# A change to a kernel

A Trainium2 kernel in raw Bass. Each change is traced through the code before it is run; then its result is given, and at the end why.

## The inputs

From the reference program:

~~~python
kernel_name = 'mk_adaln_d1_jaxref_r8_e9f245'
_drawn_inputs = setup_inputs
def setup_inputs(seed: int=0):
    np.random.seed(seed)
    _w = jnp.asarray
    def _L0_attn_setup():
        import jax, jax.numpy as jnp
        import numpy as np
        B, T, D, H = (2, 256, 128, 16)
        DH = D // H
        key = jax.random.key(seed)
        k1, k2, k3 = jax.random.split(key, 3)
        x = jax.random.normal(k1, (B, T, D), dtype=jnp.float32)
        Wqkv = jax.random.normal(k2, (D, 3 * D), dtype=jnp.float32) * (1.0 / np.sqrt(D))
        Wproj = jax.random.normal(k3, (D, D), dtype=jnp.float32) * (1.0 / np.sqrt(D))
        return {'x': x, 'Wqkv': Wqkv, 'Wproj': Wproj}
    _L0_attn_in = _L0_attn_setup()
    def _L0_ffn_setup():
        import jax, jax.numpy as jnp
        import numpy as np
        B, T, D, DFF, E = (4, 256, 128, 512, 8)
        key = jax.random.key(seed)
        ks = jax.random.split(key, 4)
        s_in = 1.0 / np.sqrt(D)
        s_ff = 1.0 / np.sqrt(DFF)
        return {'x': jax.random.normal(ks[0], (B, T, D), dtype=jnp.float32), 'gate_W': jax.random.normal(ks[1], (D, E), dtype=jnp.float32) * s_in, 'gate_b': jnp.zeros((E,), dtype=jnp.float32), 'W1': jax.random.normal(ks[2], (E, D, DFF), dtype=jnp.float32) * s_in, 'b1': jnp.zeros((E, DFF), dtype=jnp.float32), 'W2': jax.random.normal(ks[3], (E, DFF, D), dtype=jnp.float32) * s_ff, 'b2': jnp.zeros((E, D), dtype=jnp.float32)}
    _L0_ffn_in = _L0_ffn_setup()
    _L0_c = _w((lambda *s: np.random.randn(*s).astype(np.float32) * 0.05)(16, 128))
    _L0_wmod = _w((lambda *s: np.random.randn(*s).astype(np.float32) * 0.05)(128, 6 * 128) * 128 ** (-0.5))
    _d = {'L0_attn_x': _L0_attn_in['x'], 'L0_attn_Wqkv': _L0_attn_in['Wqkv'], 'L0_attn_Wproj': _L0_attn_in['Wproj'], 'L0_ffn_gate_W': _L0_ffn_in['gate_W'], 'L0_ffn_gate_b': _L0_ffn_in['gate_b'], 'L0_ffn_W1': _L0_ffn_in['W1'], 'L0_ffn_b1': _L0_ffn_in['b1'], 'L0_ffn_W2': _L0_ffn_in['W2'], 'L0_ffn_b2': _L0_ffn_in['b2'], 'L0_c': _L0_c, 'L0_wmod': _L0_wmod}
    _x0 = _d['L0_attn_x']
    _d['L0_attn_x'] = jax.random.normal(jax.random.fold_in(jax.random.key(seed), 1), (16, 512, 128), dtype=_x0.dtype)
    del _x0
    return _d
def setup_inputs(seed=0):
    import zlib
    import numpy as np
    out = dict(_drawn_inputs(seed))
    spreads = {'L0_ffn_gate_b': (0.0, 0.1), 'L0_ffn_b1': (0.0, 0.483), 'L0_ffn_b2': (0.0, 0.333)}
    factors = {}
    for name, (base, spread) in spreads.items():
        noise = np.random.default_rng([zlib.crc32(name.encode()), seed]).standard_normal(out[name].shape)
        drawn = base * np.exp(spread * noise) if base else spread * noise
        out[name] = jnp.asarray(drawn.astype(out[name].dtype))
    for name, factor in factors.items():
        out[name] = (out[name] * factor).astype(out[name].dtype)
    return out
~~~

## The kernel

This version passes the check below. Parts that the changes do not touch are left out, as marked.

~~~python
from contextlib import ExitStack
import concourse.bass as bass
from concourse import mybir
ALU = mybir.AluOpType
ACT = mybir.ActivationFunctionType
F32 = mybir.dt.float32
BF16 = mybir.dt.bfloat16
I32 = mybir.dt.int32
U32 = mybir.dt.uint32
AX_X = mybir.AxisListType.X
P = 128
PARTS = 3
NEG = -1e30
BANK = 512
EPS = 1e-5
SLOTS = 40
GROUP_SLOTS = 10
PE_XT, PE_Q, PE_K, PE_V = 8, 11, 16, 17
PE_AT, PE_PROJ, PE_H2T, PE_LOGIT, PE_LOGIT_T, PE_RANK = 14, 19, 31, 33, 35, 38
PE_MAX_T = (29, 6)
PV_SLOTS = (4, 6, 8, 9)
def block_kernel(nc, x, Wqkv, Wproj, gate_W, gate_b, W1, b1, W2, b2, c, wmod, out):
    NB, T, D = x.shape
    E = gate_W.shape[1]
    DFF = W1.shape[2]
    H = 16
    DH = D // H
    NT = T // P
    NG = H // 4
    N = NB * T
    SCALE = float(DH) ** -0.5
    ROWS = PARTS * PARTS * DH
    ROWS_MAX = ROWS + PARTS
    CAP = N + P
    SPARE = E * CAP
    RW = 388
    IDX = 3 * D
    TILES = N // P + E
    FC = DFF // P
    RING = 8
    NO_TOKEN = float(2 * N)
    assert T == BANK and D == P and NT == 4 and NG == 4 and NB % 2 == 0 and NB >= 8 and TILES % RING == 0
    parts_d = nc.dram_tensor("parts_d", [2, PARTS, DH, H, T], BF16).ap()
    mod_d = nc.dram_tensor("mod_d", [NB, 4, D], F32).ap()
    rows_d = nc.dram_tensor("rows_d", [E * CAP + P, RW], F32).ap()
    b1_d = nc.dram_tensor("b1_d", [PARTS, E * DFF], BF16).ap()
    b2_d = nc.dram_tensor("b2_d", [PARTS, E * D], BF16).ap()
    ctx = ExitStack()
    with ctx:
        def sb(name, shape, dt=F32):
            return ctx.enter_context(nc.sbuf_tensor(name, shape, dt))
        def psum(name, shape, dt=F32):
            return ctx.enter_context(nc.psum_tensor(name, shape, dt))
        def sem(name):
            return ctx.enter_context(nc.semaphore(name))
# ... lines 56 to 63 left out
        before = sb("before", [P, P], BF16)
# ... lines 65 to 73 left out
        half = sb("half", [P, NT])
# ... lines 75 to 84 left out
        NBIAS = (E * DFF + E * D) // P
# ... lines 86 to 103 left out
        HH = H // 2
# ... lines 105 to 168 left out
        names = """passed const_done ident_done gate_w_zero w_loaded c_loaded c_exp_done silu_done cT_ready cT_done
            modps_ready modn_done modT_ready modT_done modout_done mod_stored bias_loaded bias_step
            bias_stored bias_rows_loaded stacks_ones vaug_ones pv_zero setup_dve
            pad_done wffn_loaded""".split()
        names += """x_loaded ln1_stat ln1_mv rstd1_add rstd1_done xhat_done xT_ready hT_done qk_ready qk_copied
            r1_done qm_done ql_done v_ready v_copied""".split()
        names += """sn_ready sn_read rmax_done neg_hi neg_rest neg_mid neg_done maxT_ready neg_copied
            """.split()
        names += """st_ready exp_done masked pv_ready pv_copied pvT_ready rsum_done pvn_done""".split()
        names += """res_loaded wpg_done aT_ready aT_copied proj_ready x1_done ln2_stat ln2_mv rstd2_add rstd2_done
            xhat2_done h2m_done h2_done h2T_ready h2T_copied lgT_ready lgT_copied lg_ready lg_read lmax_done
            first_done fmax_done onehot_done rank_ready posm_done posm_sel pos_done base_done pos_u_done idx_moved
# ... lines 181 to 183 left out
        S = {n: sem(n) for n in names}
# ... lines 185 to 190 left out
        def after(eng, name, per, b, k):
            s = S[name] if isinstance(name, str) else name
            v = per * b + k
            if isinstance(v, int) and v <= 0:
                return
            eng.wait_ge(s, v)
        def stand(eng):
            eng.sem_inc(S["passed"], 1)
        def after_scatter(eng, b, par):
            after(eng, scattered[par], 32, b - par, 64)
        STACK_DMAS = 4
        block = ctx.enter_context(nc.Block())
        def steps(eng, step):
            for s in range(6):
                step(s, s % 2, s < NB, 1 <= s <= NB, s >= 2, s >= 3)
            with eng.Fori(3, NB // 2) as i:
                step(2 * i, 0, True, True, True, True)
                step(2 * i + 1, 1, True, True, True, True)
            for s in range(NB, NB + 3):
                step(s, s % 2, False, s <= NB, s <= NB + 1, True)
        @block.sync
        def _(sp):
# ... lines 213 to 235 left out
            sp.wait_ge(S["mod_stored"], 16)
            def step(s, p, qkv, mx, soft, close):
                b = s
                if not isinstance(s, int) or s + 1 < NB:
# ... lines 240 to 243 left out
                if soft:
                    load_max(s - 2, p, 1)
                if qkv:
                    for i in range(2):
                        for g in range(NG):
                            after(sp, stack_loaded[g], 16 * STACK_DMAS, b - 1, 16 * STACK_DMAS) if i == 0 else None
                        after(sp, "ql_done", 2, b, i + 1)
                        for j in range(PARTS):
# ... lines 252 to 255 left out
                for g in range(NG):
                    if g == NG - 1 and mx:
                            load_max(s - 1, 1 - p, 0)
                    if qkv:
                        after(sp, "st_ready", SLOTS, b - 2, GROUP_SLOTS * (g + 1))
                        q_d = parts_d[0].rearrange("i d h n -> (i d) (h n)")[:, 4 * g * T:4 * (g + 1) * T]
# ... lines 262 to 283 left out
            def load_max(b, par, half):
                after(sp, "neg_copied", 2, b, half + 1)
                sp.dma_start(qst[par][ROWS:ROWS_MAX, HH * half:HH * (half + 1), :], neg_T[:, :])\
                    .then_inc(max_loaded[half], 16)
            def xt_d(b):
                return x[b].rearrange("(t p) d -> p t d", p=P)
            def mod_row(b):
                return mod_d[b]
            sp.dma_start(w1[:, :].rearrange("p (e f) -> p e f", e=E), W1.rearrange("e p f -> p e f"))\
                .then_inc(S["wffn_loaded"], 16)
# ... lines 294 to 311 left out
            def load(k, r):
                if not isinstance(k, int):
                    after(sp, "y_done", 1, k, 1 - RING)
                    after(sp, "idx_done", 1, k, 1 - RING)
                row = sp.value_load(t_row_i[0:1, bass.ds(k, 1)], min_val=0, max_val=SPARE)
                sp.dma_start(rows[r], rows_d[bass.ds(row, P), :]).then_inc(row_loaded[r], 16)
# ... lines 318 to 323 left out
        def _(pool):
# ... lines 325 to 367 left out
            def rstd(mv, var, r, add, done, b):
                g.tensor_tensor(var[:, :], mv[:, :, 1], eps[:, :], op=ALU.add).then_inc(S[add], 1)
                after(pool, add, 1, b, 1)
                g.tensor_tensor(r[:, :], var[:, :], half[:, :], op=ALU.pow).then_inc(S[done], 1)
            def split(b, i):
                after(pool, "qk_copied", 4, b, 2 * i + 2)
                g.tensor_tensor(qk_r[:, i, :], qk_f[:, i, :], qk_parts[:, i, 0, :], op=ALU.subtract)\
                    .then_inc(S["r1_done"], 1)
            def split_last(b, i):
                after(pool, "qm_done", 2, b, i + 1)
                g.tensor_tensor(qk_parts[:, i, 2, :], qk_r[:, i, :], qk_parts[:, i, 1, :], op=ALU.subtract)\
                    .then_inc(S["ql_done"], 1)
            def mask(b, pair):
                after(pool, "exp_done", SLOTS, b, 5 * (pair + 1))
                stand(pool)
                v = probs[pair // 2 % 2][:, 5 * (pair % 2):5 * (pair % 2) + 5, :]
                for blocks, n in ((v[:, 0:4:2, 0:P], (2, 1)),
                                  (v[:, 1:5:2, 0:2 * P].rearrange("p a (b n) -> p a b n", b=2), (2, 2)),
                                  (v[:, 4, :].rearrange("p (a n) -> p a n", a=2)[:, :, 0:P], (2, 1))):
                    pat = [[0, n[0]], [0, n[1]], [1, P]] if n[1] > 1 else [[0, n[0]], [1, P]]
                    last = g.affine_select(out=blocks, in_=blocks, compare_op=ALU.is_ge, fill=0.0, base=0,
                                           pattern=pat, channel_multiplier=-1)
                last.then_inc(S["masked"], 1)
            def step(s, p, qkv, mx, soft, close):
                for q in range(SLOTS):
                    if soft and q % 5 == 1 and q > 1:
                        mask(s - 2, q // 5 - 1)
                    if qkv and q == 2:
                        after(pool, "ln1_mv", NT, s, NT)
                        after(pool, "xhat_done", NT, s - 1, NT)
                        rstd(mv1, var1, rstd1, "rstd1_add", "rstd1_done", s)
                    if close and q == 3:
                        b = s - 3
                        after(pool, "res_loaded", 48, b, 48)
                        after(pool, "proj_ready", 1, b - 1, 1)
                        g.tensor_tensor(wpg[:, :], wproj[:, :], modb[:, 1 - p, 0, :], op=ALU.mult)\
                            .then_inc(S["wpg_done"], 1)
                        after_scatter(pool, b - 2, 1 - p)
                        stand(pool)
                        col = pack[1 - p][:, :, IDX:IDX + 1]
                        g.tensor_scalar(col, col, float(2 * T), None, op0=ALU.add).then_inc(S["idx_moved"], 1)
                    if qkv and q == PE_Q + 3:
                        split(s, 0)
                    if qkv and q == PE_Q + 5:
                        split_last(s, 0)
                    if qkv and q == PE_K + 3:
                        split(s, 1)
                    if qkv and q == PE_K + 5:
                        split_last(s, 1)
                    if close and q == PE_PROJ + 5:
                        after(pool, "ln2_mv", NT, s - 3, NT)
                        after(pool, "xhat2_done", NT, s - 4, NT)
                        rstd(mv2, var2, rstd2, "rstd2_add", "rstd2_done", s - 3)
                    if close and q == PE_PROJ + 8:
                        b = s - 3
                        mb = modb[:, 1 - p, :, :]
                        after(pool, "xhat2_done", NT, b, NT)
                        g.tensor_tensor(h2m[:, :, :], xhat2[:, :, :],
                                        mb[:, 1, :].unsqueeze(1).to_broadcast([P, NT, D]), op=ALU.mult)\
                            .then_inc(S["h2m_done"], 1)
                        after(pool, "h2m_done", 1, b, 1)
                        g.tensor_tensor(pack[1 - p][:, :, 0:D], h2m[:, :, :],
                                        mb[:, 2, :].unsqueeze(1).to_broadcast([P, NT, D]), op=ALU.add)\
                            .then_inc(S["h2_done"], 1)
                if soft:
                    mask(s - 2, 7)
                if close:
                    b = s - 3
                    after(pool, "pos_u_done", 1, b, 1)
# ... lines 437 to 440 left out
                    for t in range(NT):
                        g.indirect_dma_start(
                            out=rows_d, out_offset=bass.IndirectOffsetOnAxis(ap=pos_u[:, 1 - p, t:t + 1], axis=0),
                            in_=pack[1 - p][:, t, :], in_offset=None, bounds_check=E * CAP - 1, oob_is_err=False)\
                            .then_inc(scattered[1 - p], 16)
            steps(pool, step)
            def store(k, r, n):
                after(pool, row_loaded[r], 16, n, 16)
                after(pool, out_stored[r], 16, n - 1, 16)
                stand(pool)
                g.tensor_copy(idx_u[:, r:r + 1], rows[r][:, IDX:IDX + 1]).then_inc(S["idx_done"], 1)
                pool.wait_ge(S["idx_done"], k + 1)
                pool.wait_ge(S["y_done"], k + 1)
                stand(pool)
                g.indirect_dma_start(
                    out=out.rearrange("b t d -> (b t) d"),
                    out_offset=bass.IndirectOffsetOnAxis(ap=idx_u[:, r:r + 1], axis=0),
                    in_=y_b[r], in_offset=None, bounds_check=N - 1, oob_is_err=False).then_inc(out_stored[r], 16)
            for r in range(RING):
                store(r, r, 0)
# ... lines 461 to 466 left out
        def _(act):
# ... lines 468 to 471 left out
            def copy_out(dst, src, name):
                a.activation(dst, src, ACT.Copy).then_inc(S[name], 1)
            def exp(b, q):
                gr = q // GROUP_SLOTS
                if q % GROUP_SLOTS == 0:
                    after(act, "pv_ready", NG, b, gr - 1)
                after(act, "st_ready", SLOTS, b, q + 1)
                a.activation(probs[gr % 2][:, q % GROUP_SLOTS, :], st_ps[:, q % 2, :], ACT.Exp, scale=SCALE)\
                    .then_inc(S["exp_done"], 1)
            def pv_copy(b, gr):
                after(act, "pv_ready", NG, b, gr + 1)
                after(act, "pvT_ready", NG, b, gr - 1)
                copy_out(pvs[:, gr % 2, :], pv_ps[:, :], "pv_copied")
            def step(s, p, qkv, mx, soft, close):
                for q in range(SLOTS):
                    if close and q == 0:
                        pv_copy(s - 3, 2)
                    if close and q == 10:
                        pv_copy(s - 3, 3)
                    if soft and q == 20:
                        pv_copy(s - 2, 0)
                    if soft and q == 30:
                        pv_copy(s - 2, 1)
                    if qkv and q == PE_XT + 1:
                        after(act, "xT_ready", 1, s, 1)
                        after(act, "v_ready", 1, s - 2, 1)
                        a.activation(hT[:, p, :], m0_ps[:, :], ACT.Identity, bias=modT[:, 0, bass.ds(s, 1)],
                                     scale=modT[:, 1, bass.ds(s, 1)]).then_inc(S["hT_done"], 1)
                    for i, at in ((0, PE_Q + 1), (1, PE_K + 1)):
                        if qkv and q == at:
                            after(act, "qk_ready", 2, s, i + 1)
                            copy_out(qk_f[:, i, :], m0_ps[:, :], "qk_copied")
                        if qkv and q == at + 1:
                            after(act, parts_stored[i], 16 * PARTS, s - 1, 16 * PARTS)
                            copy_out(qk_parts[:, i, 0, :], m0_ps[:, :], "qk_copied")
                    if mx and q == PE_V + 2:
                        b = s - 1
                        after(act, "v_ready", 1, b, 1)
                        after(act, "pv_ready", NG, b - 2, NG)
                        a.activation(vaug[1 - p][:, :, :, 0:DH],
                                     m1_ps[:, :].rearrange("p (t h d) -> p t h d", t=NT, h=H), ACT.Copy)\
                            .then_inc(S["v_copied"], 1)
                    for half, there, b in ((0, mx, s - 1), (1, soft, s - 2)):
                        if there and q == PE_MAX_T[half] + 1 + (half == 0):
                            after(act, "maxT_ready", 2, b, half + 1)
                            after(act, max_loaded[1 - half], 16, b - (1 - half), 16)
                            copy_out(neg_T[:, :], m1_ps[0:PARTS * HH, :].bitcast(BF16)[:, 0:T], "neg_copied")
                    if close and q == PE_AT + 1:
                        after(act, "aT_ready", 1, s - 3, 1)
                        after(act, "proj_ready", 1, s - 4, 1)
                        copy_out(attnT[:, :], m0_ps[:, :], "aT_copied")
                    if close and q == PE_H2T + 1:
                        after(act, "h2T_ready", 1, s - 3, 1)
                        after(act, "lgT_ready", 1, s - 4, 1)
                        copy_out(h2T[:, :], m0_ps[:, :], "h2T_copied")
                    if close and q == PE_LOGIT + 1:
                        after(act, "lgT_ready", 1, s - 3, 1)
                        after(act, "lg_ready", 1, s - 4, 1)
                        copy_out(logitT[:, :], m0_ps[:, 0:P], "lgT_copied")
                    if soft:
                        exp(s - 2, q)
            steps(act, step)
            def gelu(k, r):
                act.wait_ge(S["hB_ready"], k + 1)
                if not (isinstance(k, int) and k < 2):
                    after(act, "gT_ready", 1, k, -1)
                a.activation(hg[r], h_ps[:, r, :], ACT.Gelu).then_inc(S["gelu_done"], 1)
# ... lines 539 to 544 left out
        def _(pe):
            t_ = nc.tensor
            def mm(o, l, r, start=True, stop=True):
                return t_.matmul(o, l, r, start=start, stop=stop, skip_group_check=True)
            pe.wait_ge(S["const_done"], 16)
            pe.wait_ge(S["silu_done"], 1)
# ... lines 551 to 563 left out
            def sn_unit(b, par, u):
# ... lines 565 to 568 left out
                o = sn_ps[:, u % 3, :]
                parts = {0: [(0, 3, 0)], 1: [(0, 0, 0), (0, 2, P)], 2: [(1, 3, 0)], 3: [(1, 0, 0), (1, 2, P)],
                         4: [(0, 1, 0), (1, 1, 2 * P)]}[k]
                for hd, t, col in parts:
                    h = 2 * pair + hd
                    mm(o[:, col:col + (t + 1) * P], qst[par][0:ROWS, h, t * P:(t + 1) * P],
# ... lines 575 to 577 left out
            def st_unit(b, par, u):
# ... lines 579 to 582 left out
                o = st_ps[:, u % 2, :]
                parts = {0: [(0, 0, 0)], 1: [(0, 3, 0), (0, 1, P)], 2: [(1, 0, 0)], 3: [(1, 3, 0), (1, 1, P)],
                         4: [(0, 2, 0), (1, 2, 2 * P)]}[k]
                for hd, t, col in parts:
                    h = 2 * pair + hd
                    last = mm(o[:, col:col + T - t * P], kst[par][0:ROWS_MAX, h, t * P:(t + 1) * P],
                              qst[par][0:ROWS_MAX, h, t * P:T])
                last.then_inc(S["st_ready"], 1)
            def pv(b, par, gr, j):
                if j == 0:
                    after(pe, "masked", H // 2, b, 2 * gr + 2)
                    after(pe, "pv_copied", NG, b, gr)
                    after(pe, "v_copied", 1, b, 1)
                for hd in range(4):
                    base_u, X = 5 * (hd // 2), hd % 2
                    u, col = {0: (2 * X, 0), 1: (2 * X + 1, P), 2: (4, 2 * P * X), 3: (2 * X + 1, 0)}[j]
                    last = mm(pv_ps[32 * hd:32 * hd + DH + 1, j * P:T], vaug[par][:, j, 4 * gr + hd, :],
                              probs[gr % 2][:, base_u + u, col:col + T - j * P], start=j == 0, stop=j == NT - 1)
                if j == NT - 1:
                    last.then_inc(S["pv_ready"], 1)
            def pv_transpose(b, gr):
                after(pe, "pv_copied", NG, b, gr + 1)
                for t in range(NT):
                    last = t_.transpose(m1_ps[:, t * P:(t + 1) * P], pvs[:, gr % 2, t * P:(t + 1) * P], ident[:, :])
                last.then_inc(S["pvT_ready"], 1)
            def four_transposes(ps, src, name):
                for t in range(NT):
                    last = t_.transpose(ps[:, t * P:(t + 1) * P], src[:, t, :], ident[:, :])
                last.then_inc(S[name], 1)
            def step(s, p, qkv, mx, soft, close):
                for q in range(SLOTS):
                    later = not isinstance(s, int)
                    if close and q == 2:
                        after(pe, "pvn_done", NG, s - 3, 2)
                        pv_transpose(s - 3, 2)
                    if close and q == 12:
                        if later or s - 2 < NB:
                            after(pe, "neg_copied", 2, s - 2, 2)
                        after(pe, "pvn_done", NG, s - 3, 3)
                        pv_transpose(s - 3, 3)
                    if soft and q == 22:
                        if later or s - 1 < NB:
                            after(pe, "v_copied", 1, s - 1, 1)
                        after(pe, "neg_copied", 2, s - 2, 2)
                        after(pe, "pvn_done", NG, s - 3, NG)
                        pv_transpose(s - 2, 0)
                    if soft and q == 32:
                        if later or s - 1 < NB:
                            after(pe, "neg_copied", 2, s - 1, 1)
                        after(pe, "pvn_done", NG, s - 2, 1)
                        pv_transpose(s - 2, 1)
                    if qkv and q == PE_XT:
                        after(pe, "xhat_done", NT, s, NT)
                        after(pe, "qk_copied", 4, s - 1, 4)
                        after(pe, "base_done", 1, s - 4, 1)
                        four_transposes(m0_ps, xhat, "xT_ready")
                    for i, at in ((0, PE_Q), (1, PE_K)):
                        if qkv and q == at:
                            after(pe, "hT_done", 1, s, 1)
                            after(pe, "qk_copied", 4, s, 2 * i)
                            if i == 1:
                                after(pe, "aT_copied", 1, s - 3, 1)
                            mm(m0_ps[:, :], wqkv[:, i * D:(i + 1) * D], hT[:, p, :]).then_inc(S["qk_ready"], 1)
                    if mx and q == PE_V:
                        after(pe, "hT_done", 1, s - 1, 1)
                        after(pe, "neg_copied", 2, s - 2, 2)
                        after(pe, "pvn_done", NG, s - 3, NG)
                        for t in range(NT):
                            last = mm(m1_ps[:, t * P:(t + 1) * P], hT[:, 1 - p, t * P:(t + 1) * P],
                                      wqkv[:, 2 * D:3 * D])
                        last.then_inc(S["v_ready"], 1)
                    for half, there, b in ((0, mx, s - 1), (1, soft, s - 2)):
                        if there and q == PE_MAX_T[half]:
                            if half == 0:
                                after(pe, "v_copied", 1, b, 1)
                                after(pe, "pvn_done", NG, b - 1, 1)
                            else:
                                after(pe, "neg_copied", 2, b, 1)
                                after(pe, "pvn_done", NG, b - 1, 3)
                            after(pe, "neg_done", 2, b, half + 1)
                            for t in range(NT):
                                last = t_.transpose(
                                    m1_ps[0:PARTS * HH, :].bitcast(BF16)[:, t * P:(t + 1) * P],
                                    neg_parts[:, half, t, :, :].rearrange("p i h -> p (i h)"), ident_b[:, :])
                            last.then_inc(S["maxT_ready"], 1)
                    if close:
                        b = s - 3
                        if q == PE_AT:
                            after(pe, "pvn_done", NG, b, NG)
                            if qkv:
                                after(pe, "qk_copied", 4, s, 2)
                            else:
                                after(pe, "base_done", 1, b - 1, 1)
                            four_transposes(m0_ps, attn[:, :, :, :].rearrange("p t h d -> p t (h d)"), "aT_ready")
                        if q == PE_PROJ:
                            after(pe, "aT_copied", 1, b, 1)
                            after(pe, "wpg_done", 1, b, 1)
                            if qkv:
                                after(pe, "qk_copied", 4, s, 4)
                            for t in range(NT):
                                last = mm(m0_ps[:, t * P:(t + 1) * P], attnT[:, t * P:(t + 1) * P], wpg[:, :])
                            last.then_inc(S["proj_ready"], 1)
                        if q == PE_H2T:
                            after(pe, "x1_done", 1, b, 1)
                            after(pe, "h2_done", 1, b, 1)
                            four_transposes(m0_ps, pack[1 - p][:, :, 0:D], "h2T_ready")
                        if q == PE_LOGIT:
                            after(pe, "h2T_copied", 1, b, 1)
                            for t in range(NT):
                                last = mm(m0_ps[32 * t:32 * t + 32, 0:P], gate_w[:, :], h2T[:, t * P:(t + 1) * P])
                            last.then_inc(S["lgT_ready"], 1)
                        if q == PE_LOGIT_T:
                            after(pe, "lgT_copied", 1, b, 1)
                            t_.transpose(m0_ps[:, 0:P], logitT[:, :], ident[:, :]).then_inc(S["lg_ready"], 1)
                        if q == PE_RANK:
                            after(pe, "onehot_done", 1, b, 1)
                            after(pe, "lg_read", 1, b, 1)
                            for t in range(NT + 1):
                                o = m0_ps[:, t * E:(t + 1) * E]
                                for u in range(min(t, NT)):
# ... lines 703 to 705 left out
                            last.then_inc(S["rank_ready"], 1)
                    if mx:
                        sn_unit(s - 1, 1 - p, q)
                    if soft:
                        st_unit(s - 2, p, q)
                    if q % GROUP_SLOTS in PV_SLOTS:
                        j = PV_SLOTS.index(q % GROUP_SLOTS)
                        gr = q // GROUP_SLOTS - 1
                        if gr < 0 and close:
                            pv(s - 3, 1 - p, 3, j)
                        if gr >= 0 and soft:
# ... lines 717 to 721 left out
            def load_expert(k):
                return pe.value_load(t_e_i[0:1, bass.ds(k, 1)], min_val=0, max_val=E - 1)
            def turn(k, rb, n):
                r = rb % 2
                after(pe, row_loaded[rb], 16, n, 16)
                if not (isinstance(k, int) and k < 2):
                    after(pe, "tB_copied", 1, k, -1)
                t_.transpose(hT_ps[r][:, 0:P], rows[rb][:, 0:D], ident[:, :]).then_inc(S["tB_ready"], 1)
            def up(k, r):
                e = load_expert(k)
                if not (isinstance(k, int) and k < 2):
                    after(pe, "gelu_done", 1, k, -1)
                mm(h_ps[:, r, :], ones3[:, :], b1p[:, bass.ds(e * DFF, DFF)], stop=False)
                after(pe, "tB_copied", 1, k, 1)
                mm(h_ps[:, r, :], h2T_b[r], w1[:, bass.ds(e * DFF, DFF)], start=False).then_inc(S["hB_ready"], 1)
            def turn_hidden(k, r):
                after(pe, "gelu_done", 1, k, 1)
                if not (isinstance(k, int) and k < 2):
                    after(pe, "gT_copied", 1, k, -1)
                for f in range(FC):
                    last = t_.transpose(gT_ps[:, r, f * P:(f + 1) * P], hg[r][:, f * P:(f + 1) * P], ident[:, :])
                last.then_inc(S["gT_ready"], 1)
            def down(k, r):
                e = load_expert(k)
                if not (isinstance(k, int) and k < 2):
                    after(pe, "ygb_done", 1, k, -1)
                mm(y_ps[r][:, 0:D], ones3[:, :], b2p[:, bass.ds(e * D, D)], stop=False)
                after(pe, "gT_copied", 1, k, 1)
                for f in range(FC):
                    last = mm(y_ps[r][:, 0:D], hgT[r][:, f * P:(f + 1) * P],
                              w2[:, bass.ds(e * (FC * D) + f * D, D)], start=False, stop=f == FC - 1)
                last.then_inc(S["yB_ready"], 1)
# ... lines 754 to 774 left out
        def _(dve):
            v = nc.vector
            dve.wait_ge(S["c_exp_done"], 1)
            dve.wait_ge(S["c_loaded"], 32)
            v.tensor_scalar(c_exp[:, :], c_exp[:, :], 1.0, None, op0=ALU.add).then_inc(S["setup_dve"], 1)
            dve.wait_ge(S["setup_dve"], 1)
            v.reciprocal(c_exp[:, :], c_exp[:, :]).then_inc(S["setup_dve"], 1)
            dve.wait_ge(S["setup_dve"], 2)
            v.tensor_tensor(c_silu[:, :], c_in[:, :], c_exp[:, :], op=ALU.mult).then_inc(S["silu_done"], 1)
            dve.wait_ge(S["cT_ready"], 1)
            v.tensor_copy(c_T[:, :], m0_ps[:, 0:NB]).then_inc(S["cT_done"], 1)
# ... lines 786 to 792 left out
            dve.wait_ge(S["modT_done"], 1)
            v.tensor_scalar(modT[:, 1, :], modT[:, 1, :], 1.0, None, op0=ALU.add).then_inc(S["modT_done"], 1)
            v.memset(pv_ps[:, :], 0.0).then_inc(S["pv_zero"], 1)
            dve.wait_ge(S["modn_done"], 2)
            n0 = 2
            for src, dst in ((2, 0), (5, 3)):
                v.tensor_scalar(mod_t0[:, :], mod_n[:, src, :], 0.0, 2.0, op0=ALU.is_ge, op1=ALU.mult)\
                    .then_inc(S["setup_dve"], 1)
                v.scalar_tensor_tensor(out=mod_t1[:, :], in0=mod_n[:, src, :], scalar=-1.0, in1=mod_n[:, src, :],
                                       op0=ALU.mult, op1=ALU.max).then_inc(S["setup_dve"], 1)
                n0 += 2
                dve.wait_ge(S["setup_dve"], n0)
                v.tensor_scalar(mod_t1[:, :], mod_t1[:, :], 0.25, None, op0=ALU.max).then_inc(S["setup_dve"], 1)
                n0 += 1
                dve.wait_ge(S["setup_dve"], n0)
                v.scalar_tensor_tensor(out=mod_out[:, dst, :], in0=mod_t0[:, :], scalar=-1.0, in1=mod_t1[:, :],
                                       op0=ALU.add, op1=ALU.mult).then_inc(S["setup_dve"], 1)
                n0 += 1
                dve.wait_ge(S["setup_dve"], n0)
            v.tensor_scalar(mod_out[:, 1, :], mod_n[:, 4, :], 1.0, None, op0=ALU.add).then_inc(S["setup_dve"], 1)
            v.tensor_copy(mod_out[:, 2, :], mod_n[:, 3, :]).then_inc(S["setup_dve"], 1)
            dve.wait_ge(S["setup_dve"], n0 + 2)
# ... lines 815 to 817 left out
            dve.wait_ge(S["bias_step"], 1)
            v.tensor_tensor(bias_r[:, :], bias_in[:, :], bias_parts[:, 0, :], op=ALU.subtract)\
                .then_inc(S["bias_step"], 1)
            dve.wait_ge(S["bias_step"], 2)
            v.tensor_copy(bias_parts[:, 1, :], bias_r[:, :]).then_inc(S["bias_step"], 1)
            dve.wait_ge(S["bias_step"], 3)
            v.tensor_tensor(bias_parts[:, 2, :], bias_r[:, :], bias_parts[:, 1, :], op=ALU.subtract)\
                .then_inc(S["bias_step"], 2)
            dve.wait_ge(S["const_done"], 16)
            dve.wait_ge(S["w_loaded"], 64)
            def layer_stats(src, tiles, stats, stat):
                for t in tiles:
                    v.bn_stats(stats[:, t, :], src(t)).then_inc(S[stat], 1)
            def layer_mv(stats, mv, stat, mvd, b):
                after(dve, stat, NT, b, NT)
                stand(dve)
                for t in range(NT):
                    v.bn_aggr(mv[:, t, :], stats[:, t, :]).then_inc(S[mvd], 1)
            def normalise(dst, src, tiles, mv, r, name):
                for t in tiles:
                    v.tensor_scalar(dst[:, t, :], src(t), mv[:, t, 0:1], r[:, t:t + 1],
                                    op0=ALU.subtract, op1=ALU.mult).then_inc(S[name], 1)
            def divide(b, gr):
                after(dve, "pvT_ready", NG, b, gr + 1)
                m = m1_ps[:, :].rearrange("p (t h d) -> p t h d", t=NT, h=4)
                v.reciprocal(rsum[:, :, :], m[:, :, :, DH]).then_inc(S["rsum_done"], 1)
                after(dve, "rsum_done", NG, b, gr + 1)
                if gr == 0:
                    after(dve, "aT_ready", 1, b - 1, 1)
                v.tensor_tensor(attn[:, :, 4 * gr:4 * gr + 4, :], m[:, :, :, 0:DH],
                                rsum[:, :, :].unsqueeze(3).to_broadcast([P, NT, 4, DH]), op=ALU.mult)\
                    .then_inc(S["pvn_done"], 1)
            def row_maxima(b, half):
                after(dve, "sn_read", 2 * SLOTS, b, SLOTS * (half + 1))
                by_head = rmax[:, :, HH * half:HH * (half + 1)].rearrange("p t (a x) -> p t a x", x=2)
                bm = bmax[:, 4 * half:4 * half + 4, :, :]
                v.tensor_reduce(by_head[:, 3, :, :], bm[:, :, 0:4:2, :], axis=AX_X, op=ALU.max)\
                    .then_inc(S["rmax_done"], 1)
                v.tensor_reduce(by_head[:, 2, :, :], bm[:, :, 1:5:2, 1:4], axis=AX_X, op=ALU.max)\
                    .then_inc(S["rmax_done"], 1)
                v.tensor_reduce(by_head[:, 1, :, :], bm[:, :, 4, :].rearrange("p a (x k) -> p a x k", x=2),
                                axis=AX_X, op=ALU.max).then_inc(S["rmax_done"], 1)
                v.tensor_copy(by_head[:, 0, :, :], bm[:, :, 1:5:2, 0]).then_inc(S["rmax_done"], 1)
            def negate(b, half):
                m, r, parts = rmax[:, :, HH * half:HH * (half + 1)], neg_r[:, half, :, :], neg_parts[:, half, :, :, :]
                after(dve, "rmax_done", 8, b, 4 * half + 4)
                after(dve, "maxT_ready", 2, b - 1, half + 1)
                v.tensor_scalar(parts[:, :, 0, :], m, -1.0, None, op0=ALU.mult).then_inc(S["neg_hi"], 1)
                after(dve, "neg_hi", 2, b, half + 1)
                v.scalar_tensor_tensor(out=r, in0=m, scalar=-1.0, in1=parts[:, :, 0, :],
                                       op0=ALU.mult, op1=ALU.subtract).then_inc(S["neg_rest"], 1)
                after(dve, "neg_rest", 2, b, half + 1)
                v.tensor_copy(parts[:, :, 1, :], r).then_inc(S["neg_mid"], 1)
                after(dve, "neg_mid", 2, b, half + 1)
                v.tensor_tensor(parts[:, :, 2, :], r, parts[:, :, 1, :], op=ALU.subtract)\
                    .then_inc(S["neg_done"], 1)
            def choose(b):
                after(dve, "lg_ready", 1, b, 1)
                m = m0_ps[:, 0:P].rearrange("p (t e) -> p t e", t=NT)[:, :, 0:E]
                v.tensor_tensor(logit[:, :, :], m, gate_bias[:, :].unsqueeze(1).to_broadcast([P, NT, E]), op=ALU.add)\
                    .then_inc(S["lg_read"], 1)
                after(dve, "lg_read", 1, b, 1)
                v.tensor_reduce(lmax[:, :], logit[:, :, :], axis=AX_X, op=ALU.max).then_inc(S["lmax_done"], 1)
                after(dve, "lmax_done", 1, b, 1)
                v.tensor_tensor(first[:, :, :], logit[:, :, :], lmax[:, :].unsqueeze(2).to_broadcast([P, NT, E]),
                                op=ALU.is_ge).then_inc(S["first_done"], 1)
                after(dve, "first_done", 2, b, 1)
                v.tensor_tensor(first[:, :, :], first[:, :, :], rank_of_e[:, :].unsqueeze(1).to_broadcast([P, NT, E]),
                                op=ALU.mult).then_inc(S["first_done"], 1)
                after(dve, "first_done", 2, b, 2)
                v.tensor_reduce(fmax[:, :], first[:, :, :], axis=AX_X, op=ALU.max).then_inc(S["fmax_done"], 1)
                after(dve, "fmax_done", 1, b, 1)
                after(dve, "rank_ready", 1, b - 1, 1)
                v.tensor_tensor(onehot[:, :, :], rank_of_e[:, :].unsqueeze(1).to_broadcast([P, NT, E]),
                                fmax[:, :].unsqueeze(2).to_broadcast([P, NT, E]), op=ALU.is_equal)\
                    .then_inc(S["onehot_done"], 1)
            def place(b, par):
                after(dve, "rank_ready", 1, b, 1)
                m = m0_ps[:, 0:(NT + 1) * E].rearrange("p (t e) -> p t e", t=NT + 1)
                after(dve, "base_done", 1, b - 1, 1)
                v.tensor_tensor(posm[:, :, :], m[:, 0:NT, :], base[:, :].unsqueeze(1).to_broadcast([P, NT, E]),
                                op=ALU.add).then_inc(S["posm_done"], 1)
                after(dve, "posm_done", 1, b, 1)
                v.tensor_tensor(base[:, :], m[:, NT, :], base[:, :], op=ALU.add).then_inc(S["base_done"], 1)
                v.tensor_tensor(posm[:, :, :], posm[:, :, :], onehot[:, :, :], op=ALU.mult).then_inc(S["posm_sel"], 1)
                after(dve, "posm_sel", 1, b, 1)
                v.tensor_reduce(pos[:, :], posm[:, :, :], axis=AX_X, op=ALU.add).then_inc(S["pos_done"], 1)
                after(dve, "pos_done", 1, b, 1)
                after_scatter(dve, b - 2, par)
                v.tensor_copy(pos_u[:, par, :], pos[:, :]).then_inc(S["pos_u_done"], 1)
            def step(s, p, qkv, mx, soft, close):
# ... lines 909 to 911 left out
                for q in range(SLOTS):
                    if qkv and q == 0:
                        after(dve, "x_loaded", 16, s, 16)
                        after(dve, "rstd1_add", 1, s - 1, 1)
                    if qkv and q < 2:
                        layer_stats(xs, (2 * q, 2 * q + 1), stats1, "ln1_stat")
                    if qkv and q == 2:
                        layer_mv(stats1, mv1, "ln1_stat", "ln1_mv", s)
                    if qkv and q == 5:
                        after(dve, "rstd1_done", 1, s, 1)
                        after(dve, "xT_ready", 1, s - 1, 1)
                    if qkv and q in (5, 6):
                        normalise(xhat, xs, (2 * q - 10, 2 * q - 9), mv1, rstd1, "xhat_done")
                    for i, at in ((0, PE_Q + 4), (1, PE_K + 4)):
                        if qkv and q == at:
                            after(dve, "r1_done", 2, s, i + 1)
                            v.tensor_copy(qk_parts[:, i, 1, :], qk_r[:, i, :]).then_inc(S["qm_done"], 1)
                    if q % GROUP_SLOTS == 3:
                        gr = (q // GROUP_SLOTS - 2) % NG
                        if gr >= 2 and close:
                            divide(b, gr)
                        if gr < 2 and soft:
                            divide(s - 2, gr)
                    if close and q == PE_PROJ + 1:
                        after(dve, "proj_ready", 1, b, 1)
                        after(dve, "res_loaded", 48, b, 48)
                        after_scatter(dve, b - 2, 1 - p)
                        v.tensor_tensor(pack[1 - p][:, :, D:2 * D], m0_ps[:, :].rearrange("p (t d) -> p t d", t=NT),
                                        xres[:, 1 - p, :, :], op=ALU.add).then_inc(S["x1_done"], 1)
                    if close and q == PE_PROJ + 2:
                        after(dve, "x1_done", 1, b, 1)
                        after(dve, "rstd2_add", 1, b - 1, 1)
                    if close and q in (PE_PROJ + 2, PE_PROJ + 3):
                        t = 2 * (q - PE_PROJ - 2)
                        layer_stats(x1s, (t, t + 1), stats2, "ln2_stat")
                    if close and q == PE_PROJ + 4:
                        layer_mv(stats2, mv2, "ln2_stat", "ln2_mv", b)
                    if close and q == PE_PROJ + 6:
                        after(dve, "rstd2_done", 1, b, 1)
                        after(dve, "h2m_done", 1, b - 1, 1)
                    if close and q in (PE_PROJ + 6, PE_PROJ + 7):
                        t = 2 * (q - PE_PROJ - 6)
                        normalise(xhat2, x1s, (t, t + 1), mv2, rstd2, "xhat2_done")
                    if mx:
                        after(dve, "sn_ready", SLOTS, s - 1, q + 1)
                        v.tensor_reduce(bmax[:, q // 5, q % 5, :],
                                        sn_ps[:, q % 3, :].rearrange("p (k n) -> p k n", k=4),
                                        axis=AX_X, op=ALU.max).then_inc(S["sn_read"], 2)
                    for half, there, mb in ((0, mx, s - 1), (1, soft, s - 2)):
                        if there and q == PE_MAX_T[half] - 5:
                            row_maxima(mb, half)
                        if there and q == PE_MAX_T[half] - 2:
                            negate(mb, half)
                    if close and q == PE_LOGIT_T + 1:
                        choose(b)
                    if close and q == PE_RANK + 1:
                        place(b, 1 - p)
            steps(dve, step)
            dve.wait_ge(S["base_done"], NB)
            dve.wait_ge(S["const_done"], 16)
            n = [0]
            def link(ins):
                n[0] += 1
                ins.then_inc(S["tab_step"], 1)
                dve.wait_ge(S["tab_step"], n[0])
            v.tensor_copy(base_i[:, :], base[0:1, :]).then_inc(S["base_i_done"], 1)
            link(v.tensor_tensor(cnt[:, :], base[0:1, :], e_cap[:, :], op=ALU.subtract))
            link(v.tensor_tensor(nt_cmp[:, :, :], cnt[:, :].unsqueeze(2).to_broadcast([1, E, N // P]),
                                 m_128[:, :].unsqueeze(1).to_broadcast([1, E, N // P]), op=ALU.is_gt))
            link(v.tensor_reduce(nt_e[:, :], nt_cmp[:, :, :], axis=AX_X, op=ALU.add))
            link(v.tensor_tensor(nt_m[:, :, :], low_e[:, :, :], nt_e[:, :].unsqueeze(1).to_broadcast([1, E, E]),
                                 op=ALU.mult))
            link(v.tensor_reduce(nt_end[:, :], nt_m[:, :, :], axis=AX_X, op=ALU.add))
            link(v.tensor_tensor(t_ge[:, :, :], t_iota[:, :].unsqueeze(2).to_broadcast([1, TILES, E]),
                                 nt_end[:, :].unsqueeze(1).to_broadcast([1, TILES, E]), op=ALU.is_ge))
            link(v.tensor_tensor(t_gn[:, :, :], t_ge[:, :, :], nt_e[:, :].unsqueeze(1).to_broadcast([1, TILES, E]),
                                 op=ALU.mult))
            link(v.tensor_reduce(t_e[:, :], t_ge[:, :, :], axis=AX_X, op=ALU.add))
            link(v.tensor_reduce(t_b[:, :], t_gn[:, :, :], axis=AX_X, op=ALU.add))
            link(v.tensor_tensor(t_row[:, :], t_iota[:, :], t_b[:, :], op=ALU.subtract))
            link(v.tensor_scalar(t_row[:, :], t_row[:, :], float(P), None, op0=ALU.mult))
            link(v.scalar_tensor_tensor(out=t_row1[:, :], in0=t_e[:, :], scalar=float(CAP), in1=t_row[:, :],
                                        op0=ALU.mult, op1=ALU.add))
            link(v.tensor_scalar(t_row_i[:, :], t_row1[:, :], float(SPARE), None, op0=ALU.min))
            link(v.tensor_scalar(t_e_i[:, :], t_e[:, :], float(E - 1), None, op0=ALU.min))
            v.tensor_copy(t_b[:, :], t_e[:, :]).then_inc(S["tab_done"], 1)
            def tile_in(k, r):
                dve.wait_ge(S["tB_ready"], k + 1)
                if not (isinstance(k, int) and k < 2):
                    after(dve, "hB_ready", 1, k, -1)
                v.tensor_copy(h2T_b[r], hT_ps[r][:, 0:P]).then_inc(S["tB_copied"], 1)
            def tile_hidden(k, r):
                dve.wait_ge(S["gT_ready"], k + 1)
                if not (isinstance(k, int) and k < 2):
                    after(dve, "yB_ready", 1, k, -1)
                v.tensor_copy(hgT[r], gT_ps[:, r, :]).then_inc(S["gT_copied"], 1)
            def tile_close(k, rb, n):
                r = rb % 2
                dve.wait_ge(S["yB_ready"], k + 1)
                after(dve, row_loaded[rb], 16, n, 16)
                v.tensor_tensor(ygb[r], y_ps[r][:, 0:D], rows[rb][:, 2 * D:3 * D], op=ALU.mult)\
                    .then_inc(S["ygb_done"], 1)
                dve.wait_ge(S["ygb_done"], k + 1)
                if not (isinstance(n, int) and n == 0):
                    after(dve, out_stored[rb], 16, n - 1, 16)
                v.tensor_tensor(y_b[rb], ygb[r], rows[rb][:, D:2 * D], op=ALU.add).then_inc(S["y_done"], 1)
# ... lines 1018 to 1032 left out
_INS = ["L0_attn_x", "L0_attn_Wqkv", "L0_attn_Wproj", "L0_ffn_gate_W", "L0_ffn_gate_b", "L0_ffn_W1", "L0_ffn_b1",
        "L0_ffn_W2", "L0_ffn_b2", "L0_c", "L0_wmod"]
def kernel(**inputs):
# ... lines 1036 to 1041 left out
    for name in _INS:
        a = _np.ascontiguousarray(inputs[name])
        arrays[f"in_{name}_dram"] = a
        args.append(nc.dram_tensor(f"in_{name}_dram", a.shape, _mybir.dt.from_np(a.dtype), kind="ExternalInput").ap())
    shape = inputs["L0_attn_x"].shape
    args.append(nc.dram_tensor("out_0_dram", shape, F32, kind="ExternalOutput").ap())
    block_kernel(nc, *args)
    r = _run(nc, [arrays], core_ids=[0])
    return r.results[0]["out_0_dram"]
~~~

## The check

Each version is built for the chip and then run in the instruction-level simulator with its race detector on. The run must end, and the outputs must be finite and agree with the reference within bounds. A version can fail by a data race, a semaphore race, a deadlock, NaN or inf, wrong values, a read of memory that it has not written, or a refusal by the build. The simulator fills memory that was never written with NaN and refuses most reads of bytes that still belong to an earlier tile. The race detector takes semaphore waits and drains, with what follows from them, as order. Queue order serves between TensorE's matmuls and transposes, except in the row-tile case below; on another engine it does not order a compute instruction's write after an earlier compute instruction's read, whatever the distance. It also counts as data races, when nothing orders them, two engines on one PSUM bank and 32-partition quadrant, reads included; two matmuls from different row tiles of one tiling mode into one bank and quadrant; and two Pool instructions in which different Q7 cores both read or both write the same 16 partitions, the cores being counted from each operand's start partition. A wait on an engine's compute instruction covers its earlier compute instructions. Most reads of SBUF or PSUM bytes last written under another tensor's name are refused, padding included.

## Change 1, to the kernel above

~~~diff
--- before.py
+++ after.py
@@ -15,9 +15,9 @@
 EPS = 1e-5
 SLOTS = 40
 GROUP_SLOTS = 10
-PE_XT, PE_Q, PE_K, PE_V = 8, 11, 16, 17
-PE_AT, PE_PROJ, PE_H2T, PE_LOGIT, PE_LOGIT_T, PE_RANK = 14, 19, 31, 33, 35, 38
-PE_MAX_T = (29, 6)
+PE_XT, PE_Q, PE_K, PE_V = 8, 10, 13, 18
+PE_AT, PE_PROJ, PE_H2T, PE_LOGIT, PE_LOGIT_T, PE_RANK = 16, 19, 31, 33, 35, 39
+PE_MAX_T = (28, 7)
 PV_SLOTS = (4, 6, 8, 9)
 def block_kernel(nc, x, Wqkv, Wproj, gate_W, gate_b, W1, b1, W2, b2, c, wmod, out):
     NB, T, D = x.shape
@@ -504,7 +504,7 @@
                         if qkv and q == at + 1:
                             after(act, parts_stored[i], 16 * PARTS, s - 1, 16 * PARTS)
                             copy_out(qk_parts[:, i, 0, :], m0_ps[:, :], "qk_copied")
-                    if mx and q == PE_V + 2:
+                    if mx and q == PE_V + 1:
                         b = s - 1
                         after(act, "v_ready", 1, b, 1)
                         after(act, "pv_ready", NG, b - 2, NG)
@@ -512,7 +512,7 @@
                                      m1_ps[:, :].rearrange("p (t h d) -> p t h d", t=NT, h=H), ACT.Copy)\
                             .then_inc(S["v_copied"], 1)
                     for half, there, b in ((0, mx, s - 1), (1, soft, s - 2)):
-                        if there and q == PE_MAX_T[half] + 1 + (half == 0):
+                        if there and q == PE_MAX_T[half] + 1:
                             after(act, "maxT_ready", 2, b, half + 1)
                             after(act, max_loaded[1 - half], 16, b - (1 - half), 16)
                             copy_out(neg_T[:, :], m1_ps[0:PARTS * HH, :].bitcast(BF16)[:, 0:T], "neg_copied")
@@ -640,8 +640,6 @@
                         if qkv and q == at:
                             after(pe, "hT_done", 1, s, 1)
                             after(pe, "qk_copied", 4, s, 2 * i)
-                            if i == 1:
-                                after(pe, "aT_copied", 1, s - 3, 1)
                             mm(m0_ps[:, :], wqkv[:, i * D:(i + 1) * D], hT[:, p, :]).then_inc(S["qk_ready"], 1)
                     if mx and q == PE_V:
                         after(pe, "hT_done", 1, s - 1, 1)
@@ -670,15 +668,13 @@
                         if q == PE_AT:
                             after(pe, "pvn_done", NG, b, NG)
                             if qkv:
-                                after(pe, "qk_copied", 4, s, 2)
+                                after(pe, "qk_copied", 4, s, 4)
                             else:
                                 after(pe, "base_done", 1, b - 1, 1)
                             four_transposes(m0_ps, attn[:, :, :, :].rearrange("p t h d -> p t (h d)"), "aT_ready")
                         if q == PE_PROJ:
                             after(pe, "aT_copied", 1, b, 1)
                             after(pe, "wpg_done", 1, b, 1)
-                            if qkv:
-                                after(pe, "qk_copied", 4, s, 4)
                             for t in range(NT):
                                 last = mm(m0_ps[:, t * P:(t + 1) * P], attnT[:, t * P:(t + 1) * P], wpg[:, :])
                             last.then_inc(S["proj_ready"], 1)
@@ -858,14 +854,16 @@
                 v.tensor_reduce(by_head[:, 1, :, :], bm[:, :, 4, :].rearrange("p a (x k) -> p a x k", x=2),
                                 axis=AX_X, op=ALU.max).then_inc(S["rmax_done"], 1)
                 v.tensor_copy(by_head[:, 0, :, :], bm[:, :, 1:5:2, 0]).then_inc(S["rmax_done"], 1)
-            def negate(b, half):
+            def negate(b, half, first_two):
                 m, r, parts = rmax[:, :, HH * half:HH * (half + 1)], neg_r[:, half, :, :], neg_parts[:, half, :, :, :]
-                after(dve, "rmax_done", 8, b, 4 * half + 4)
-                after(dve, "maxT_ready", 2, b - 1, half + 1)
-                v.tensor_scalar(parts[:, :, 0, :], m, -1.0, None, op0=ALU.mult).then_inc(S["neg_hi"], 1)
-                after(dve, "neg_hi", 2, b, half + 1)
-                v.scalar_tensor_tensor(out=r, in0=m, scalar=-1.0, in1=parts[:, :, 0, :],
-                                       op0=ALU.mult, op1=ALU.subtract).then_inc(S["neg_rest"], 1)
+                if first_two:
+                    after(dve, "rmax_done", 8, b, 4 * half + 4)
+                    after(dve, "maxT_ready", 2, b - 1, half + 1)
+                    v.tensor_scalar(parts[:, :, 0, :], m, -1.0, None, op0=ALU.mult).then_inc(S["neg_hi"], 1)
+                    after(dve, "neg_hi", 2, b, half + 1)
+                    v.scalar_tensor_tensor(out=r, in0=m, scalar=-1.0, in1=parts[:, :, 0, :],
+                                           op0=ALU.mult, op1=ALU.subtract).then_inc(S["neg_rest"], 1)
+                    return
                 after(dve, "neg_rest", 2, b, half + 1)
                 v.tensor_copy(parts[:, :, 1, :], r).then_inc(S["neg_mid"], 1)
                 after(dve, "neg_mid", 2, b, half + 1)
@@ -958,13 +956,13 @@
                                         sn_ps[:, q % 3, :].rearrange("p (k n) -> p k n", k=4),
                                         axis=AX_X, op=ALU.max).then_inc(S["sn_read"], 2)
                     for half, there, mb in ((0, mx, s - 1), (1, soft, s - 2)):
-                        if there and q == PE_MAX_T[half] - 5:
+                        if there and q == PE_MAX_T[half] - 6:
                             row_maxima(mb, half)
-                        if there and q == PE_MAX_T[half] - 2:
-                            negate(mb, half)
+                        if there and q in (PE_MAX_T[half] - 4, PE_MAX_T[half] - 3):
+                            negate(mb, half, q == PE_MAX_T[half] - 4)
                     if close and q == PE_LOGIT_T + 1:
                         choose(b)
-                    if close and q == PE_RANK + 1:
+                    if close and q == PE_RANK:
                         place(b, 1 - p)
             steps(dve, step)
             dve.wait_ge(S["base_done"], NB)
~~~

### Trace

1. The hunks, in order.
   - Constants: on `m0_ps`, Q moves 11→10, K 16→13, AT 14→16 and RANK 38→39. On `m1_ps`, V moves 17→18 and `PE_MAX_T` (29, 6)→(28, 7). The Pool split slots and the DVE `qm_done` slots follow.
   - Scalar V copy: `PE_V + 1`, so slot 19 as before.
   - Scalar `neg_T` copy: half 0 moves 31→29, half 1 moves 7→8.
   - K matmul: the `aT_copied` wait is removed.
   - AT: the wait becomes `qk_copied` 4s+4. PROJ loses that same wait.
   - `negate` is cut in two. It touches `rmax`, `neg_r`, `neg_parts`, `neg_hi` and `neg_rest`.
   - DVE calls: `row_maxima` at 22 and 1, `negate` at 24/25 and 3/4. `place` at `PE_RANK` stays at 39.

2. Bank `m0_ps`, middle trip s=5. The PE order is XT 8, Q 10, K 13, AT 16, PROJ 19, H2T 31, LOGIT 33, LOGIT_T 35, RANK 39.
   - XT waits `qk_copied` 20 and `base_done` 2. `place` of batch 1 in step 4 supplies the latter.
   - Q waits `hT_done` 6, so the Scalar read of xT has finished.
   - K waits `qk_copied` 22, which covers both Q copies (Scalar slots 11 and 12).

3. Does K need the removed `aT_copied`? It used to follow AT (slot 14) in the bank. Now K precedes AT. The earlier batch's attention transpose left the bank long before, through PROJ (`aT_copied`), `x1_done`, `lg_read` and `base_done`. The lost wait guards nothing here.

4. AT writes over K. `after(pe, "qk_copied", 4, s, 4)` asks for 24, which is both copies of Q and of K. The last comes at Scalar slot 15. PROJ then waits `aT_copied`, whose read is later than the K copies, so its deleted wait is already implied. For s=NB and above there is no Q or K, and AT waits `base_done` b. For s below 3 there is no AT, and the next XT waits for all four copies.

5. Rank and place. PE at 39 waits `onehot_done` and `lg_read`, produced at DVE slot 36. DVE at 39 first reduces unit 39, which PE issues after the rank matmuls, and then waits `rank_ready`. Neither waits on the next step. XT of the next step waits `base_done`; the `posm` read of the bank is an earlier DVE instruction and is covered.

6. Bank `m1_ps`. The PE order is group 2 at 2, MAX_T half 1 at 7, group 3 at 12, V at 18, group 0 at 22, MAX_T half 0 at 28, group 1 at 32. This is the old order.
   - Slot 7 waits `pvn_done` 4(b-1)+3, produced by `divide` at DVE slot 3.
   - Slot 12 waits `neg_copied` 2(s-2)+2, from Scalar slot 8.
   - V waits `pvn_done` of group 3, from DVE slot 13.
   - Slot 22 waits `v_copied`, from slot 19. Slot 28 waits `pvn_done` of group 0, from slot 23.
   - Slot 32 waits `neg_copied` 2(s-1)+1, now from Scalar slot 29.
   Every reuse has a wait, so no bank is shared by two engines at once. The Trainium skill's PSUM page makes that a bank × quadrant error, reads included.

7. Split `negate`, batch 0. Half 0 runs in step 1: `row_maxima` at 22 waits `sn_read` 40, and twenty units of 2 at slots 0..19 give exactly 40. At 24, `rmax_done` 4 is waited, `neg_hi` becomes 1 and is waited, and `neg_rest` becomes 1. At 25 the second part waits `neg_rest` 1. Half 1 runs in step 2: `rmax_done` 8 at slot 3, `neg_rest` 2 at slot 4. Half 0 of batch 1 follows at slot 24 with 12 and 3. The increments keep the order of the formulas 2b+half+1.

8. Can anything overwrite a buffer between the parts? Between 24 and 25 DVE issues only a `bmax` reduce and, in other slots, layer work. `neg_r[:, half]` has a slice per half. Its next write follows an `rmax_done` wait on later DVE work, covering the earlier reads. `neg_parts` is held by `maxT_ready` of the previous batch before part 0 is written; parts 1 and 2 come after it.

9. `bmax` and `rmax`, write after read on one engine. `row_maxima` half 0 reads groups 0..3 at slot 22; group 0 is rewritten in the next step, after the wait at 24. Half 1 reads groups 4..7 at slot 1; group 4 is rewritten at slot 20, after the wait at 3. `rmax` is rewritten a step later, after `neg_rest` was waited. All are ordered by semaphores.

10. Q/K splitting. Pool split 0 at 13 needs Scalar slot 12; DVE `qm` at 14; `split_last` at 15. Split 1 at 16 needs Scalar 15; DVE at 17; `split_last` at 18. For `qk_r` of step s, `qk_copied` 4s+2i+2 includes a Scalar copy that waited `parts_stored` of s-1, which follows `ql_done` and `qm_done`. For `qk_f`, DVE waited `r1_done` of s-1 before its `xhat_done` of s, which leads through XT and `hT_done` to Q and the copy.

11. Is there a cycle across slots? K at PE 13 needs the Scalar copy in slot 12, placed before `exp(12)`; the preceding `exp(11)` needs PE slot 11. AT at 16 needs Scalar 15, after `exp(14)`. pv group 0 at PE 14 needs Pool mask 1 at slot 11, ahead of split 0. Group 1 at 24 needs Pool 21, whose predecessors reach only DVE 17. All dependencies point to earlier slots.

12. Scalar slot 29 precedes `pv_copy` 1 at 30, a swap from before. It waits `maxT_ready` from PE 28 and `max_loaded[1]` of s-2. SP issues that load at the start of step s, after `neg_copied` from Scalar slot 8. Half 1 at slot 8 waits `max_loaded[0]`, issued in step s-1. `neg_T` is thus reloaded only after its DMA. SP's half-0 load still follows the `st_ready` wait for group 2.

13. V: `vaug[1 - p]` is overwritten after `pv_ready` of batch s-3 (PE slot 9). `hT[:, p]` is rewritten after `v_ready` of s-2, issued in step s-1. The ends also hold: in step 1 there is no soft work, and MAX_T half 0 waits only `v_copied` and `neg_done` 1; in step NB+1, `mx` is false and half 1 of batch NB-1 proceeds.

14. Attention buffers: `divide` of group 0 at DVE 23 waits `aT_ready` of s-3, from PE 16. `attnT` is rewritten at Scalar 17 after `proj_ready` of s-4. No operand, shape or space changes.

15. The hidden waits of `sn_unit`, `st_unit` and parts of SP's `step` are left out and cannot be traced; the small slot moves leave their printed producers at earlier slots. The riskiest access is AT writing `m0_ps` right after K, closed by `after(pe, "qk_copied", 4, s, 4)`. The forecast is a pass; any remaining danger lies in an unseen wait.

Verdict before the run: it passes the check (chance of passing: 91 in 100).

### Result

The version passed the check.

## Why change 1 passed

A near version deadlocked:

~~~text
DeadlockException: Deadlock detected!
simulate(): machine quiescent with 6 timeline(s) still parked — deadlock:
  The program has branches, so an instruction said to be still to come may never run.
  Core 0: PL is stuck at I-1205 (EventSemaphore, just before kernel.py:442): pos_u_done (Sem186) is 0 and must be >= 1. Nothing found on this core adds to it.
  Core 0: PE is stuck at I-4466 (EventSemaphore, just before kernel.py:610): xhat_done (Sem131) is 16 and must be >= 20. DVE I-9299 (TensorScalarPtr, kernel.py:834) would add 1, but comes 1 instruction after I-9298, where DVE is stuck; 15 more instructions would add to it.
[cut]
~~~

From that version to this one:

~~~diff
--- before.py
+++ after.py
@@ -963,5 +963,5 @@
                     if close and q == PE_LOGIT_T + 1:
                         choose(b)
-                    if close and q == PE_RANK + 1:
+                    if close and q == PE_RANK:
                         place(b, 1 - p)
             steps(dve, step)
~~~

`PE_RANK` moved from 38 to 39, while Pool, Scalar, PE and DVE walk `for q in range(SLOTS):` with SLOTS 40, so the last slot is 39. The line that keeps this right is `if close and q == PE_RANK:`: DVE runs `place` in slot 39, after its unit-39 reduce. PE issues the rank matmuls ahead of that unit and waits only for slot-36 results, so no circle forms.

The near version kept `PE_RANK + 1`, which is now 40. `place` is then never emitted for any batch. The message agrees: `pos_u_done` is 0 and "Nothing found on this core adds to it". Pool therefore stops at `after(pool, "pos_u_done", 1, b, 1)` at the end of step 3 and never reaches the step-4 `rstd`. DVE likely parks on `rstd1_done` at 5, since its next instruction is the step-4 `normalise`. PE then waits for `xhat_done` 20 = 4·4+4 with 16 present.

The rule comes from the code and the message: an action keyed to a slot outside the loop is silently absent.

On a chip. No chip run of this version is shown, and a pass in the simulator leaves that open.

The trace in hindsight. The forecast was right. Step 5 decided it: it puts the rank matmuls and `place` in slot 39, in an order that can progress, though neither it nor step 1 says that 39 is the loop's last slot. Step 11 is false in "All dependencies point to earlier slots": `place` in slot 39 waits for `rank_ready` from PE slot 39, and `exp(q)` waits for `st_ready` of PE slot q. Step 8 is inexact in "in other slots, layer work": in slot 25 itself the `normalise` of `xhat2` (`PE_PROJ + 6`) is issued between the two parts of `negate`, harmlessly, since it touches none of their buffers. Step 15 ranked AT after K as riskiest; the near run broke at `place`. The pass settles, for the simulator, the doubt about unseen waits in `sn_unit`, `st_unit` and SP's `step`, which step 15 left open.

To carry over. When slot constants in a statically walked schedule are moved, recompute every condition with an offset from them and check that it stays below the loop bound, because an action outside it vanishes and its semaphore is never raised. For a consumer that shares its producer's slot, check the issue order inside that slot on both engines.
